# A change to a kernel

A Trainium2 kernel in raw Bass. Each change is traced through the code before it is run; then its result is given, and at the end why.

## The inputs

The reference program's inputs, by name, type and shape:

~~~text
x: float32 [1, 2048, 256]
ctx_1024: float32 [1, 1601, 256]
mask_BxSxS2_ik1: int32 [1, 2048, 1601]
L0_attn_W_in: float32 [256, 1024]
L0_attn_conv_w: float32 [512, 4]
L0_attn_conv_b: float32 [512]
L0_attn_W_x: float32 [512, 32]
L0_attn_W_dt: float32 [16, 512]
L0_attn_b_dt: float32 [512]
L0_attn_A_log: float32 [512, 16]
L0_attn_D: float32 [512]
L0_attn_W_out: float32 [512, 256]
L0_xattn_Wq: float32 [256, 256]
L0_xattn_bq: float32 [256]
L0_xattn_Wk: float32 [256, 256]
L0_xattn_bk: float32 [256]
L0_xattn_Wv: float32 [256, 256]
L0_xattn_bv: float32 [256]
L0_ffn_router_w: float32 [256, 16]
L0_ffn_router_bias: float32 [16]
L0_ffn_expert_gate_w: float32 [15, 256, 128]
L0_ffn_expert_up_w: float32 [15, 256, 128]
L0_ffn_expert_down_w: float32 [15, 128, 256]
L0_ffn_conv_w: float32 [128, 256, 3]
L0_ffn_shared_up_w: float32 [256, 128]
L0_ffn_shared_down_w: float32 [128, 256]
~~~

## The kernel

This version passes the check below. Parts that the changes do not touch are left out, as marked.

~~~python
import concourse.bass as bass
from concourse import mybir
from contextlib import ExitStack
F32 = mybir.dt.float32
F32R = mybir.dt.float32r
I32 = mybir.dt.int32
U32 = mybir.dt.uint32
ALU = mybir.AluOpType
ACT = mybir.ActivationFunctionType
AXX = mybir.AxisListType.X
ds = bass.ds
P = 128
BANK = 512
SEQ = 2048
DM = 256
KE = DM // P
NT = SEQ // P
EPS = 1e-5
DI = 512
KM = DI // P
NS = 16
NTAP = 4
CH = BANK
CHT = CH // P
NQ = SEQ // CH
QC = P // 32
NG = NS // QC
TILES = KM * NG * QC
STEPS = KM * NG
PE_LAST = 58
NB, NDA, NDT, NH = 8, 5, 5, 3
SHIFT = 20
PE_XNT, PE_X, PE_C = 1, (5, 6, 15, 17), (8, 12, 19, 23)
PE_PROJ, PE_Z, PE_XS, PE_BR, PE_V = (27, 28, 30, 31), (33, 34, 36, 37), 42, (45, 46, 49, 50), (52, 53, 58, 60)
ACT_NORM, ACT_XT, ACT_X, ACT_C, ACT_SILU = -2, 7, (11, 12, 21, 23), (16, 20, 27, 31), 33
ACT_Z, ACT_XS, ACT_BR, ACT_V, ACT_ZS = (39, 40, 42, 43), 49, (52, 53, 56, 57), (58, 60, 64, 66), 76
ACT_Z0, ACT_ZS0 = (2, 3, 5, 6), 12
DVE_MOM, DVE_RES, DVE_DT, DVE_NEXT = -18, (29, 30, 32, 33), (56, 58, 62, 64), 40
PREPS = 18
PE_PREP, ACT_PREP = [34 + 2 * n for n in range(PREPS)], [41 + 2 * n for n in range(PREPS)]
POOL_RSTD, POOL_U = -8, (65, 67, 71, 73)
SLOTS = range(-20, 80)
def front_time(q, k):
    return 4 + k * 3 // 5 if q == 1 else TILES * (q - 1) - SHIFT + k
def front_slots(t, first=1):
    return [(q, k) for q in range(first, NQ + 1) for k in SLOTS if front_time(q, k) == t and (q > 1 or k >= 0)]
SK = 1601
KC = (SK + P - 1) // P
SKP = KC * P
SKE = SK + SK % 2
NEG = -1.0e10
SCALE = 1.0 / 16.0
NE = 16
NX = NE - 1
FI = 128
KS = 3
NCH = SEQ // BANK
WE = 2 * KE * FI + DM
BF16 = mybir.dt.bfloat16
ROW = DM + 2
NTILE = 46
NPAIR = NTILE // 2
XT, YT = 4, 3
YB, HALF = 4, 2
AWAY = 1.0e6
STRIDE = SEQ + P
ZERO_AT = (3, 5, 7, 9)
FILLS = 1 + len(ZERO_AT)
LOGIT_STEP, RANK_STEP = 6, 8
ACT_EXPERTS, ACT_PADS = (9, 10, 11, 12, 13, 14), 7
def chain(eng, sem, base):
    n = [0]
    def link(ins):
        n[0] += 1
        ins.then_inc(sem, 1)
        eng.wait_ge(sem, base + n[0])
    return link, n
def scan_block(nc, x, w, x_res, shared, following, load_next, clear_next, make_pad, ident, power, ps):
    with ExitStack() as ctx:
        def sb(name, shape, dt=F32, stack=ctx):
            return stack.enter_context(nc.sbuf_tensor(name, shape, dt))
        def sem(name):
            return ctx.enter_context(nc.semaphore(name))
# ... lines 84 to 109 left out
        b_in = sb("b_in", [P, NB, CH])
        h = sb("h", [P, NH * QC, CH])
        dt, u = dt_u[:, :, 0, :], dt_u[:, :, 1, :]
        dt_rep, u_rep = rep[:, :, :, 0, :], rep[:, :, :, 1, :]
        psF = ps[:, 0:2 * BANK].rearrange("p (s n) -> p s n", s=2)
        psY = ps[:, 2 * BANK:3 * BANK]
        psA = ps[:, 3 * BANK:8 * BANK].rearrange("p (s n) -> p s n", s=NDA)
        psL = [psF[:, 0, 0:DM], psF[:, 1, 0:DM]] + [psA[:, t % NDA, 0:DM] for t in (TILES * NQ - 5, TILES * NQ - 4)]
        x_in, x_rest, s_win, s_small, s_zero, s_alog = sem("x_in"), sem("x_rest"), [sem("w_x_in"), sem("w_z_in")], sem("small_in"), sem("zeroed"), sem("alog_in")
        pick_ready, diag_ready = sem("pick_ready"), sem("diag_ready")
        s_conv, s_wout = sem("conv_in"), sem("w_out_in")
        ident_ok = sem("ident_ok")
        a_exp, consts_ready = sem("a_exp"), sem("consts_ready")
        dve_link, act_link = sem("dve_link"), sem("act_link")
        mv_ready, rstd_ready = sem("mv_ready"), sem("rstd_ready")
        shift_ready = sem("shift_ready")
        xn_ready, xnT_ps, xnT_ready = sem("xn_ready"), sem("xnT_ps"), sem("xnT_ready")
        x_ps, x_evac, c_ps, c_evac, z_ps, z_evac = sem("x_ps"), sem("x_evac"), sem("c_ps"), sem("c_evac"), sem("z_ps"), sem("z_evac")
        tap_done, conv_done, xc_ready, zs_ready = sem("tap_done"), sem("conv_done"), sem("xc_ready"), sem("zs_ready")
        xs_ps, xs_ready, br_ps, br_ready = sem("xs_ps"), sem("xs_ready"), sem("br_ps"), sem("br_ready")
        exp_v, neg_abs, v_ps, v_evac, sp_ready, dt_ready, u_ready = sem("exp_v"), sem("neg_abs_ready"), sem("v_ps"), sem("v_evac"), sem("sp_ready"), sem("dt_ready"), sem("u_ready")
        rep_in = [[sem(f"rep_in{i}_{j}") for j in range(QC)] for i in range(2)]
        b_ready, exp_ready, scanned = sem("b_ready"), sem("exp_ready"), sem("scanned")
        saved, skipped, summed, gated = sem("saved"), sem("skipped"), sem("summed"), sem("gated")
        proj_ps, x1_done = sem("proj_ps"), sem("x1_done")
        next_moments, next_pow, prep_ps, prep_done = sem("next_moments"), sem("next_pow"), sem("prep_ps"), sem("prep_done")
        C_COLS = [(k, a, min(a + BANK, SKP)) for a in range(0, SKP, BANK) for k in range(KE)]
        C_FIRST, QK, FOLD, V_FIRST = 1, 1 + len(C_COLS), 2 + len(C_COLS), 3 + len(C_COLS)
        rep_pool = sem("rep_pool")
        def rep_sem(n, j):
            return rep_pool if n == 0 and j == QC - 1 else rep_in[n % 2][j]
        def rep_count(n, j):
            return (n // 2 + (0 if j == QC - 1 and n % 2 == 0 and n else 1)) * QC * 16
        def spread(eng, n, j):
            for r in range(QC):
                eng.dma_start(rep[32 * r:32 * r + 32, n % 2, j, :, :],
                              dt_u[32 * j:32 * j + 32, n % NDT, :, :]).then_inc(rep_sem(n, j), 16)
        block = ctx.enter_context(nc.Block())
        @block.sync
        def _(sp_):
            xv = x[0].rearrange("(n p) d -> p n d", p=P)
            sp_.dma_start(x_res[:, 0:CHT, :], xv[:, 0:CHT, :]).then_inc(x_in, 16)
            sp_.dma_start(w_in[:, :, 0:DI], w["W_in"][:, 0:DI].rearrange("(k p) n -> p k n", p=P)).then_inc(s_win[0], 16)
            sp_.dma_start(conv_w[:, :, :], w["conv_w"].rearrange("(m p) k -> p m k", p=P)).then_inc(s_conv, 16)
            sp_.dma_start(conv_b[:, :], w["conv_b"].rearrange("(m p) -> p m", p=P), allow_slow_non_contiguous=True).then_inc(s_conv, 16)
            for q in range(QC):
                sp_.dma_start(a_log[32 * q:32 * q + 32, :, :],
                              w["A_log"].rearrange("(b p) n -> p b n", p=32)).then_inc(s_alog, 16)
            sp_.dma_start(d_skip[:, :], w["D"].rearrange("(m p) -> p m", p=P), allow_slow_non_contiguous=True).then_inc(s_small, 16)
            sp_.dma_start(w_x[:, :, :], w["W_x"].rearrange("(m p) n -> p m n", p=P)).then_inc(s_small, 16)
            sp_.wait_ge(s_zero, 1)
            for m in range(KM):
                sp_.dma_start(w_dt[32 * m:32 * m + NS, :], w["W_dt"]).then_inc(s_small, 16)
            sp_.dma_start(b_dt[:, :], w["b_dt"].rearrange("(m p) -> p m", p=P), allow_slow_non_contiguous=True).then_inc(s_small, 16)
            sp_.dma_start(w_in[:, :, DI:], w["W_in"][:, DI:].rearrange("(k p) n -> p k n", p=P)).then_inc(s_win[1], 16)
            sp_.dma_start(x_res[:, CHT:, :], xv[:, CHT:, :]).then_inc(x_rest, 16)
# ... lines 166 to 178 left out
        def _(pool):
# ... lines 180 to 182 left out
            pool.memset(eps[:, :], EPS)
            pool.memset(ident[:, :], 0.0).then_inc(ident_ok, 1)
            pool.wait_ge(ident_ok, 1)
            pool.affine_select(out=ident[:, :], in_=ident[:, :], compare_op=ALU.not_equal, fill=1.0, base=0,
                               pattern=[[-1, P]], channel_multiplier=1).then_inc(ident_ok, 1)
            def inverse_deviation(q):
                pool.wait_ge(mv_ready, q + 1)
                pool.wait_ge(xn_ready, q)
                pool.tensor_tensor(rstd[:, :], mv[:, :, 1], eps[:, :], ALU.add).then_inc(rstd_ready, 1)
                pool.wait_ge(rstd_ready, 2 * q + 1)
                pool.tensor_tensor(rstd[:, :], rstd[:, :], power[:, 0:CHT], ALU.pow).then_inc(rstd_ready, 1)
                if q >= 2:
                    pool.wait_ge(rstd_ready, 2 * (q + 1))
                    pool.tensor_tensor(shift[:, :], mv[:, :, 0], rstd[:, :], ALU.mult).then_inc(shift_ready, 1)
                    pool.wait_ge(shift_ready, 2 * q - 3)
                    pool.tensor_scalar(shift[:, :], shift[:, :], -1.0, None, ALU.mult).then_inc(shift_ready, 1)
# ... lines 199 to 213 left out
            for t in range(TILES * NQ):
# ... lines 215 to 228 left out
                for c, k in front_slots(t):
                    if k == POOL_RSTD and 2 <= c < NQ:
                        inverse_deviation(c)
                    if k in POOL_U and c < NQ:
                        i = KM * c + POOL_U.index(k)
                        pool.wait_ge(dt_ready, i + 1)
                        pool.tensor_tensor(u[:, i % NDT, :], dt[:, i % NDT, :], xc[c % 2][:, i % KM, :], ALU.mult).then_inc(u_ready, 1)
            pool.wait_ge(next_moments, 1)
            pool.tensor_tensor(next_rstd[:, 0:2], next_mv[:, 0:2, 1], eps[:, 0:2], ALU.add).then_inc(next_pow, 1)
            pool.wait_ge(next_pow, 1)
            pool.tensor_tensor(next_rstd[:, 0:2], next_rstd[:, 0:2], power[:, 0:2], ALU.pow)
        @block.scalar
        def _(act):
            link, _n = chain(act, act_link, 0)
            def evac_x(q, m):
                act.wait_ge(x_ps, KM * q + m + 1)
                act.activation(xp[:, m, NTAP - 1:], psF[:, m % 2, :], ACT.Copy).then_inc(x_evac, 1)
            def evac_z(q, m):
                if q >= 2:
                    act.wait_ge(proj_ps, CHT * (q - 1))
                act.wait_ge(z_ps, KM * q + m + 1)
                act.activation(zs[q % 2][:, m, :], psF[:, m % 2, :], ACT.Copy).then_inc(z_evac, 1)
            def evac_b(q, g):
                act.wait_ge(br_ps, NG * q + g + 1)
                if q >= 2:
                    act.wait_ge(b_ready, TILES * (q - 1))
                act.activation(b_rep[q % 2][:, g, :], psF[:, (g + 1) % 2, :], ACT.Copy).then_inc(br_ready, 1)
            def silu_z(q):
                act.wait_ge(z_evac, KM * (q + 1))
                act.activation(zs[q % 2][:, :, :], zs[q % 2][:, :, :], ACT.Silu).then_inc(zs_ready, 1)
                act.preload_act_table_set("natural_log_exp_and_others")
            def front(q, k):
# ... lines 261 to 267 left out
                if k == ACT_XT:
                    act.wait_ge(xnT_ps, q + 1)
                    act.wait_ge(z_ps, KM * q)
                    act.activation(xnT[:, :, :], psF, ACT.Copy).then_inc(xnT_ready, 1)
                    act.wait_ge(conv_done, KM)
                    act.wait_ge(c_ps, KM * (q - 1))
# ... lines 274 to 276 left out
                if k in ACT_C:
                    m = ACT_C.index(k)
                    act.wait_ge(c_ps, KM * (q - 1) + m + 1)
                    if q >= 2:
                        act.wait_ge(skipped, KM * (q - 1))
                    act.activation(xc[q % 2][:, m, :], psF[:, m % 2, :], ACT.Identity, bias=conv_b[:, m:m + 1]).then_inc(c_evac, 1)
                if k in ACT_Z:
                    evac_z(q, ACT_Z.index(k))
                if k == ACT_SILU:
                    act.wait_ge(c_evac, KM * q)
                    act.activation(xc[q % 2][:, :, :], xc[q % 2][:, :, :], ACT.Silu).then_inc(xc_ready, KM)
                    act.preload_act_table_set("natural_log_exp_and_others")
                if k == ACT_ZS:
                    silu_z(q)
                if k == ACT_XS:
                    act.wait_ge(xs_ps, q + 1)
                    act.wait_ge(br_ps, NG * q)
                    act.activation(xs[:, :], psF[:, 0, :], ACT.Copy).then_inc(xs_ready, 1)
                if k in ACT_V:
                    m = ACT_V.index(k)
                    n = KM * q + m
                    act.wait_ge(v_ps, n + 1)
                    act.activation(dt[:, n % NDT, :], psF[:, (m + 1) % 2, :], ACT.Abs, bias=b_dt[:, m:m + 1]).then_inc(v_evac, 1)
                    act.activation(psF[:, (m + 1) % 2, :], psF[:, (m + 1) % 2, :], ACT.Relu, bias=b_dt[:, m:m + 1])
                    act.wait_ge(v_evac, n + 1)
                    act.activation(dt[:, n % NDT, :], dt[:, n % NDT, :], ACT.Exp, scale=-1.0).then_inc(exp_v, 1)
                    act.wait_ge(exp_v, n + 1)
                    act.activation(dt[:, n % NDT, :], dt[:, n % NDT, :], ACT.Ln, bias=1.0).then_inc(sp_ready, 1)
                if k in ACT_BR:
                    evac_b(q, ACT_BR.index(k))
            def prepare(n):
                if n == 0:
                    act.wait_ge(proj_ps, CHT * (NQ - 1))
                    act.wait_ge(b_ready, TILES * (NQ - 1))
                act.wait_ge(prep_ps, n + 1)
                src = psF[:, n % 2, :]
                if n == 0:
                    dst = wvT[:, :, :].rearrange("p k n -> p (k n)")
                elif n < QK:
                    k, a, b = C_COLS[n - C_FIRST]
                    src, dst = src[:, 0:b - a], c_all[:, k, a:b]
                elif n == QK:
                    dst = wqk[:, :, :].rearrange("p k n -> p (k n)")
                elif n == FOLD:
                    src, dst = src[:, 0:1 + DM + KE], fold[:, 0:1 + DM + KE]
                else:
                    a = 2 * (n - V_FIRST)
                    b = min(a + 2, KC)
                    src, dst = src[:, 0:(b - a) * DM], v_all[:, a:b, :].rearrange("p c n -> p (c n)")
                act.activation(dst, src, ACT.Copy).then_inc(prep_done, 1)
            act.preload_act_table_set("natural_log_exp_and_others")
            act.wait_ge(xnT_ps, 1)
            act.activation(xnT[:, :, :], psF, ACT.Copy).then_inc(xnT_ready, 1)
            act.wait_ge(s_alog, 16 * QC)
            act.activation(a_log[:, :, :], a_log[:, :, :], ACT.Exp).then_inc(a_exp, 1)
# ... lines 332 to 340 left out
            act.wait_ge(xs_ps, 1)
            act.activation(xs[:, :], psF[:, 0, :], ACT.Copy).then_inc(xs_ready, 1)
            act.preload_act_table_set("natural_log_exp_and_others")
            for m in range(KM):
                act.wait_ge(neg_abs, m + 1)
                act.activation(u[:, m, :], u[:, m, :], ACT.Exp).then_inc(exp_v, 1)
                act.wait_ge(exp_v, m + 1)
                act.activation(u[:, m, :], u[:, m, :], ACT.Ln, bias=1.0).then_inc(sp_ready, 1)
                if m % 2:
                    evac_b(0, m - 1)
                    evac_b(0, m)
            act.wait_ge(consts_ready, 1)
            for t in range(TILES * NQ):
# ... lines 354 to 362 left out
                if t % QC == 0 and 0 <= e < STEPS * (NQ - 1):
                    act.activation(hlast[:, QC * (e % STEPS):QC * (e % STEPS) + QC],
                                   h[:, QC * (e % NH):QC * (e % NH) + QC, CH - 1], ACT.Copy).then_inc(saved, 1)
                if t in ACT_Z0:
                    evac_z(0, ACT_Z0.index(t))
# ... lines 368 to 375 left out
        def _(dve):
            link, _n = chain(dve, dve_link, 0)
            def moments(q):
                dve.wait_ge(x_in if q == 0 else x_rest, 16)
                dve.wait_ge(xn_ready, q)
                for t in range(CHT):
                    last = dve.bn_stats(stats[:, t, :], x_res[:, q * CHT + t, :])
                link(last)
                for t in range(CHT):
                    last = dve.bn_aggr(mv[:, t, :], stats[:, t, :])
                last.then_inc(mv_ready, 1)
            def normalize(q):
                dve.wait_ge(rstd_ready, 2 * (q + 1))
                dve.wait_ge(xnT_ps, q)
                for t in range(CHT):
                    last = dve.tensor_scalar(xn[:, t, :], x_res[:, q * CHT + t, :],
                                             mv[:, t, 0:1], rstd[:, t:t + 1], ALU.subtract, ALU.mult)
                last.then_inc(xn_ready, 1)
            def residual(t, out):
                row = x_res[:, t, :]
                dve.wait_ge(proj_ps, t + 1)
                dve.tensor_tensor(row, out, row, ALU.add).then_inc(x1_done, 1)
            def step_and_input(m):
                dve.wait_ge(sp_ready, m + 1)
                dve.scalar_tensor_tensor(dt[:, m, :], dt[:, m, :], 0.0, u[:, m, :], ALU.max, ALU.add).then_inc(dt_ready, 1)
                dve.wait_ge(dt_ready, m + 1)
                dve.tensor_tensor(u[:, m, :], dt[:, m, :], xc[0][:, m, :], ALU.mult).then_inc(u_ready, 1)
            def gate(n):
                q, m = n // KM, n % KM
                dve.wait_ge(summed, NG * (n + 1))
                dve.wait_ge(zs_ready, q + 1)
                dve.tensor_tensor(zs[q % 2][:, m, :], psY, zs[q % 2][:, m, :], ALU.mult).then_inc(gated, 1)
# ... lines 408 to 431 left out
            for m in range(KM):
                dve.wait_ge(v_ps, m + 1)
                dve.tensor_scalar(dt[:, m, :], psF[:, (m + 1) % 2, :], b_dt[:, m:m + 1], None, ALU.add).then_inc(v_evac, 1)
                dve.wait_ge(v_evac, m + 1)
                dve.scalar_tensor_tensor(u[:, m, :], dt[:, m, :], -1.0, dt[:, m, :], ALU.mult, ALU.min).then_inc(neg_abs, 1)
                if m % 2:
                    step_and_input(m - 1)
                    step_and_input(m)
            normalize(1)
            for t in range(TILES * NQ):
                q, k, s, j = t // TILES, t % TILES, t // QC, t % QC
                if j == 0 and s >= NH:
                    dve.wait_ge(summed, s - NH + 1)
                    if s - NH < STEPS * (NQ - 1):
                        dve.wait_ge(saved, s - NH + 1)
                dve.wait_ge(b_ready, t + 1)
                dve.wait_ge(exp_ready, t + 1)
                dve.tensor_tensor_scan(h[:, QC * (s % NH) + j, :], psA[:, t % NDA, :], b_in[:, t % NB, :],
                                       hlast[:, k:k + 1], ALU.mult, ALU.add).then_inc(scanned, 1)
                if t % 16 == 2 and t > 16:
                    gate(t // 16 - 1)
                for c, f in front_slots(t, 2):
                    if f in DVE_RES:
                        i = DVE_RES.index(f)
                        residual(CHT * (c - 2) + i, psF[:, i % 2, 0:DM])
                    if f == DVE_MOM and c < NQ:
                        moments(c)
                for c, f in front_slots(t):
                    if f in DVE_DT and c < NQ:
                        i = DVE_DT.index(f)
                        d = dt[:, (KM * c + i) % NDT, :]
                        dve.wait_ge(sp_ready, KM * c + i + 1)
                        dve.tensor_tensor(d, psF[:, (i + 1) % 2, :], d, ALU.add).then_inc(dt_ready, 1)
                if q == NQ - 1 and k == DVE_NEXT:
                    dve.wait_ge(x1_done, NT - CHT)
                    for i in range(2):
                        last = dve.bn_stats(next_stats[:, i, :], x_res[:, i, :])
                    link(last)
                    for i in range(2):
                        last = dve.bn_aggr(next_mv[:, i, :], next_stats[:, i, :])
                    last.then_inc(next_moments, 1)
            gate(KM * NQ - 1)
            for t in range(CHT):
                residual(CHT * (NQ - 1) + t, psL[t])
        @block.tensor
        def _(pe):
            def normal(q):
                pe.wait_ge(xn_ready, q + 1)
                for t in range(CHT):
                    for n in range(KE):
                        last = pe.transpose(psF[:, n, t * P:(t + 1) * P], xn[:, t, n * P:(n + 1) * P], ident[:, :])
                last.then_inc(xnT_ps, 1)
            def w_in_product(m, part):
                for n in range(KE):
                    last = pe.matmul(psF[:, m % 2, :], w_in[:, n, part * DI + m * P:part * DI + (m + 1) * P], xnT[:, n, :],
                                     start=(n == 0), stop=(n == KE - 1))
                return last
            def x_part(q, m):
                pe.wait_ge(xnT_ready, q + 1)
                if m >= 2 and q:
                    pe.wait_ge(c_evac, KM * (q - 1) + m - 1)
                elif m >= 2:
                    pe.wait_ge(x_evac, m - 1)
                w_in_product(m, 0).then_inc(x_ps, 1)
            def convolve(q, m):
                pe.wait_ge(x_evac, KM * q + m + 1)
                for n in range(NTAP):
                    last = pe.matmul(psF[:, m % 2, :], conv_d[:, m, n, :], xp[:, m, n:n + CH], start=(n == 0), stop=(n == NTAP - 1))
                last.then_inc(c_ps, 1)
            def project(q, t):
                pe.wait_ge(gated, KM * (q + 1))
                pe.wait_ge(s_wout, 16)
                for m in range(KM):
                    last = pe.matmul(psF[:, t % 2, 0:DM], zs[q % 2][:, m, t * P:(t + 1) * P], w_out[:, m, :],
                                     start=(m == 0), stop=(m == KM - 1))
                last.then_inc(proj_ps, 1)
            def last_project(t, blocks):
                for m in blocks:
                    last = pe.matmul(psL[t], zs[(NQ - 1) % 2][:, m, t * P:(t + 1) * P], w_out[:, m, :],
                                     start=(m == 0), stop=(m == KM - 1))
                return last
            def small_product(q):
                pe.wait_ge(xc_ready, KM * (q + 1))
                for m in range(KM):
                    last = pe.matmul(psF[32 * m:32 * m + 32, 0, :], w_x[:, m, :], xc[q % 2][:, m, :],
                                     start=True, stop=True)
                last.then_inc(xs_ps, 1)
            def step_size(q, m):
                pe.wait_ge(xs_ready, q + 1)
                if m >= 2 and q:
                    pe.wait_ge(dt_ready, KM * q + m - 1)
                elif q:
                    pe.wait_ge(br_ready, NG * q + m + 3)
                pe.matmul(psF[:, (m + 1) % 2, :], w_dt[:, m * P:(m + 1) * P], xs[:, :], start=True, stop=True).then_inc(v_ps, 1)
            def spread_b(q, g):
                if g >= 2 and q:
                    pe.wait_ge(br_ready, NG * q + g - 1)
                pe.matmul(psF[:, (g + 1) % 2, :], pick_b[:, QC * g:QC * g + QC, :].rearrange("p n d -> p (n d)"), xs[:, :],
                          start=True, stop=True).then_inc(br_ps, 1)
            def front(q, k):
                if k in PE_PROJ and q >= 2:
                    t = PE_PROJ.index(k)
                    if q == NQ:
                        pe.wait_ge(dt_ready, KM * NQ)
                    elif t < 2:
                        pe.wait_ge(c_evac, KM * (q - 1) + 3 + t)
                    if t >= 2:
                        pe.wait_ge(x1_done, CHT * (q - 2) + t - 1)
                    project(q - 2, t)
                if q == NQ:
                    if k in PE_PREP:
                        prepare(PE_PREP.index(k))
                    return
                if k == PE_XNT:
                    pe.wait_ge(dt_ready, KM * q)
                    pe.wait_ge(z_evac, KM * q)
                    normal(q)
                if k in PE_X:
                    x_part(q, PE_X.index(k))
                if k in PE_C:
                    if q == 1:
                        pe.wait_ge(diag_ready, 1)
                    convolve(q, PE_C.index(k))
                if k in PE_Z:
                    m = PE_Z.index(k)
                    if m >= 2:
                        pe.wait_ge(z_evac, KM * q + m - 1)
                    elif q >= 2:
                        pe.wait_ge(x1_done, CHT * (q - 2) + 3 + m)
                    else:
                        pe.wait_ge(c_evac, 3 + m)
                    w_in_product(m, 1).then_inc(z_ps, 1)
                if k == PE_XS:
                    pe.wait_ge(z_evac, KM * q + 3)
                    small_product(q)
                if k in PE_V:
                    step_size(q, PE_V.index(k))
                if k in PE_BR:
                    if k == PE_BR[0]:
                        pe.wait_ge(xs_ready, q + 1)
                        pe.wait_ge(z_evac, KM * q + 4)
                    spread_b(q, PE_BR.index(k))
            def prepare(n):
                if n == 0:
                    pe.wait_ge(x1_done, CHT * (NQ - 1))
                    pe.wait_ge(w_here, 48)
                if n >= 2:
                    pe.wait_ge(prep_done, n - 1)
                out = psF[:, n % 2, :]
                if n == 0:
                    for k in range(KE):
                        for a in range(KE):
                            last = pe.transpose(out[:, k * DM + a * P:k * DM + (a + 1) * P], w_raw[:, 2, a, k * P:(k + 1) * P], ident[:, :])
                elif n < QK:
                    if n == C_FIRST:
                        pe.wait_ge(c_here, 32)
                    k, a, b = C_COLS[n - C_FIRST]
                    for c in range(a // P, b // P):
                        last = pe.transpose(out[:, c * P - a:(c + 1) * P - a], c_raw[:, c, k * P:(k + 1) * P], ident[:, :])
                elif n == QK:
                    for k in range(KE):
                        for a in range(KE):
                            last = pe.matmul(out[:, k * DM:(k + 1) * DM], w_raw[:, 0, a, k * P:(k + 1) * P], w_raw[:, 1, a, :],
                                             start=(a == 0), stop=(a == KE - 1))
                elif n == FOLD:
                    pe.wait_ge(b_here, 48)
                    for a in range(KE):
                        pe.matmul(out[:, 0:DM], bk[:, a:a + 1].to_broadcast([P, P]), w_raw[:, 0, a, :], start=(a == 0), stop=(a == KE - 1))
                    for a in range(KE):
                        pe.matmul(out[:, DM:DM + 1], bk[:, a:a + 1].to_broadcast([P, P]), bq[:, a:a + 1], start=(a == 0), stop=(a == KE - 1))
                    for m in range(KE):
                        for a in range(KE):
                            last = pe.matmul(out[:, DM + 1 + m:DM + 2 + m], w_raw[:, 1, a, m * P:(m + 1) * P], bq[:, a:a + 1],
                                             start=(a == 0), stop=(a == KE - 1))
                else:
                    if n == V_FIRST:
                        pe.wait_ge(prep_done, QK)
                    a = 2 * (n - V_FIRST)
                    for c in range(a, min(a + 2, KC)):
                        for k in range(KE):
                            last = pe.matmul(out[:, (c - a) * DM:(c - a + 1) * DM], c_all[:, k, c * P:(c + 1) * P], wvT[:, k, :],
                                             start=(k == 0), stop=(k == KE - 1))
                last.then_inc(prep_ps, 1)
            def add_states(s):
                n, g = s // NG, s % NG
                if g == 0:
                    if n:
                        pe.wait_ge(gated, n)
                    pe.matmul(psY, skip_d[:, n % KM, :], xc[n // KM % 2][:, n % KM, :], start=True, stop=False).then_inc(skipped, 1)
                pe.wait_ge(scanned, QC * (s + 1))
                for j in range(QC):
                    last = pe.matmul(psY[32 * j:32 * j + 32, :], pick[:, :], h[:, QC * (s % NH) + j, :],
                                     start=False, stop=(g == NG - 1))
                last.then_inc(summed, 1)
# ... lines 626 to 653 left out
            for t in range(TILES * NQ):
# ... lines 655 to 659 left out
                if q == NQ - 1 and k == PE_LAST:
                    pe.wait_ge(x1_done, CHT * q)
                    pe.wait_ge(prep_done, PREPS)
                    pe.wait_ge(gated, KM * q + KM - 1)
# ... lines 664 to 670 left out
            for i in range(CHT):
                last_project(i, (KM - 1,)).then_inc(proj_ps, 1)
def attend_and_route(nc, ins, w, x_res, stats, keep, shared, late, tail_bufs, loaded, ident, scratch, ps, out):
    GRP = [(g * 4, min(g * 4 + 4, KC)) for g in range((KC + 3) // 4)]
    NGRP = len(GRP)
    SPLIT = [(0, 2 * BANK), (2 * BANK, SK)]
    KCOL = [(a * P, min(b * P, SKP)) for a, b in GRP]
    SCOL = [(n * BANK, min((n + 1) * BANK, SKE)) for n in range(NGRP)]
    with ExitStack() as ctx:
        def sb(name, shape, dt=F32, stack=ctx):
            return stack.enter_context(nc.sbuf_tensor(name, shape, dt))
        def sem(name):
            return ctx.enter_context(nc.semaphore(name))
# ... lines 684 to 757 left out
        def on(i, d):
            return 0 <= i + d < NT
        def chunk_at(i, after):
            c, r = divmod(i - after, CHT)
            return c if r == 0 and 0 <= c < NCH - 1 else None
        yv = y_dram.rearrange("(t p k) d -> p t (k d)", p=P, k=2)
        def load_y(eng, h):
            if h >= YB:
                eng.wait_ge(o_ready, HALF * (h - YB + 1))
            eng.dma_start(yb[:, h % YB, :, :], yv[:, HALF * h:HALF * (h + 1), :]).then_inc(yb_in[h % YB], 16)
        def store(eng, h):
            eng.wait_ge(o_ready, HALF * (h + 1))
            eng.dma_start(out[0, h * HALF * P:(h + 1) * HALF * P, :].rearrange("(n p) d -> p n d", p=P),
                          x_res[:, HALF * h:HALF * (h + 1), :]).then_inc(stored, 16)
        def load_expert(eng, e):
            n = KE * FI
            both = w_all[:, e, 0:2 * n].rearrange("p (k o n) -> p o k n", k=KE, o=2)
            for i, name in enumerate(("expert_gate_w", "expert_up_w")):
                eng.dma_start(both[:, i, :, :], w[name][e, :, :].rearrange("(k p) n -> p k n", p=P)).then_inc(w_exp_in, 16)
            eng.dma_start(w_all[:, e, 2 * n:], w["expert_down_w"][e, :, :]).then_inc(w_exp_in, 16)
        def write_pad(eng, e):
            row = eng.value_load(pad_row[0:1, e:e + 1], min_val=0, max_val=NX * STRIDE - P)
            eng.dma_start(xs_dram[ds(row, P), :], pad[:, :]).then_inc(pads_in, 16)
# ... lines 781 to 783 left out
            def load_mask(i):
                if on(i, 0):
                    if i >= 2:
                        sp_.wait_ge(masked, 2 * (i - 1))
                    sp_.dma_start(mask_sb[:, i % 2, :], mask[0, ds(i * P, P), :]).then_inc(mask_in[i % 2], 16)
# ... lines 789 to 823 left out
        def _(pool):
# ... lines 825 to 835 left out
            pool.iota(xn3[:, :, DM:DM + 1].rearrange("p t a -> p (t a)"), pattern=[[2 * P, NT]], base=0, channel_multiplier=2,
                      allow_small_or_imprecise_dtypes=True).then_inc(consts_made, 1)
            pool.wait_ge(b_in, 48)
            for par in range(2):
                pool.memset(pr[:, par, SK:], 0.0).then_inc(pad_zero, 1)
            def scatter(c, r):
                pool.wait_ge(pos_ready, c + 1)
                for k in range(2):
                    t = CHT * c + r
                    pool.indirect_dma_start(xs_dram[:, :], bass.IndirectOffsetOnAxis(ap=pos[:, t, k:k + 1], axis=0), xn3[:, t, :], None,
                                            bounds_check=NX * STRIDE - 1, oob_is_err=False).then_inc(rows_in, 16)
            def step(i):
                if on(i, 0):
                    if i >= 1:
                        pool.wait_ge(exp_done, i)
                    pool.wait_ge(xn2_ready, i + 1)
                    pool.tensor_tensor(x_res[:, i, :], x_res[:, i, :], bv[:, :], ALU.add).then_inc(bv_added, 1)
                if on(i, 1):
                    pool.memset(sc[:, (i + 1) % 2, :], NEG / SCALE).then_inc(filled, 1)
                if on(i, -2):
                    par = i % 2
                    pool.wait_ge(mv3, i - 1)
                    pool.tensor_tensor(rstd3s[:, par:par + 1], mv3s[:, par, 1:2], eps[:, :], ALU.add).then_inc(rstd3, 1)
                    pool.wait_ge(rstd3, 2 * (i - 2) + 1)
                    pool.tensor_tensor(rstd3s[:, par:par + 1], rstd3s[:, par:par + 1], powers[:, 0:1], ALU.pow).then_inc(rstd3, 1)
                if on(i, 3) and i >= -1:
                    pool.wait_ge(mv2, i + 2)
                    pool.tensor_tensor(rstd[:, i + 3:i + 4], mv[:, i + 3, 1:2], eps[:, :], ALU.add).then_inc(rstd2, 1)
                    pool.wait_ge(rstd2, 2 * (i + 2))
                    pool.tensor_tensor(rstd[:, i + 3:i + 4], rstd[:, i + 3:i + 4], powers[:, 0:1], ALU.pow).then_inc(rstd2, 1)
# ... lines 866 to 873 left out
            for s in range(NPAIR):
                pool.wait_ge(yt_ready, s + 1)
                pool.wait_ge(yrow_ready, s + 1)
                for a in range(2):
                    pool.indirect_dma_start(y_dram[:, :], bass.IndirectOffsetOnAxis(ap=yrow[:, 2 * s + a:2 * s + a + 1], axis=0),
                                            yt[:, s % YT, a, :], None,
                                            bounds_check=2 * SEQ - 1, oob_is_err=False).then_inc(y_out[s % YT], 16)
        @block.scalar
        def _(act):
            def p_high(i, first, last):
                if on(i, -1):
                    for g in range(first, last):
                        a, b = GRP[g]
                        act.wait_ge(pt_ps, NGRP * (i - 1) + g + 1)
                        act.activation(p_hi[:, (i - 1) % 2, a:b, :], psP[g % 2][:, 0:(b - a) * P], ACT.Copy).then_inc(pthi_ready, 1)
            def x3_copy(t):
                act.wait_ge(x3_ps, t + 1)
                act.activation(x3[:, :, ds(t * P + KS - 1, P)], psA[:, 0:KE * P].rearrange("p (k n) -> p k n", k=KE),
                               ACT.Copy).then_inc(x3_ready, 1)
            def route_exp(c):
                act.wait_ge(ex_in, c + 1)
                act.activation(ex[:, :, :], ex[:, :, :], ACT.Exp).then_inc(ex_out, 1)
            def step(i):
# ... lines 897 to 902 left out
                if on(i, 1):
                    act.wait_ge(xq_ps, i + 2)
                    act.activation(xqT[:, :, :], psA[:, 0:KE * P].rearrange("p (k n) -> p k n", k=KE), ACT.Copy).then_inc(xq_ready, 1)
                    act.wait_ge(q_ps, i + 2)
                    if i >= 1:
# ... lines 908 to 912 left out
                    act.wait_ge(q_ready, i + 2)
                    act.activation(q_hi[:, (i + 1) % 2, :, :], q[:, (i + 1) % 2, :, :], ACT.Copy).then_inc(qhi_ready, 1)
                if on(i, 0):
                    par = i % 2
# ... lines 917 to 935 left out
            def context_high(g):
                a, b = KCOL[g]
                act.activation(c_hi[:, :, a:b], c_all[:, :, a:b], ACT.Copy).then_inc(chi_ready, 1)
            context_high(0)
            step(-1)
            for g in range(1, NGRP):
                context_high(g)
            for a, b in GRP:
                act.activation(v_hi[:, a:b, :], v_all[:, a:b, :], ACT.Copy).then_inc(vhi_ready, 1)
            for i in range(NT + 2):
                step(i)
            def silu(c):
                act.wait_ge(gate_ps, c + 1)
                if c >= 2:
                    act.wait_ge(t1_ready, c - 1)
                act.activation(sg[:, c % 2, :], bank[c % 2], ACT.Silu).then_inc(sg_ready, 1)
# ... lines 952 to 964 left out
            def tile_step(s):
                if s < NPAIR:
                    act.wait_ge(xT_ps, s + 1)
                    if s >= 2:
                        act.wait_ge(gu_ps, s - 1)
                    act.activation(xT[:, s % 2, :], psX[s % 2], ACT.Copy).then_inc(xT_ready, 1)
                if 0 <= s - 1 < NPAIR:
                    i = s - 1
# ... lines 973 to 976 left out
                if 0 <= s - 3 < NPAIR:
# ... lines 978 to 981 left out
                    if i >= YT:
                        act.wait_ge(y_out[i % YT], 32 * (i // YT))
                    act.activation(yt[:, i % YT, :, :], psY[i % 2].rearrange("p (a n) -> p a n", a=2), ACT.Copy).then_inc(yt_ready, 1)
            for s in range(NPAIR + 3):
                tile_step(s)
# ... lines 987 to 997 left out
            def moments(t):
                dve.bn_stats(stats2[:, t % 2, :], x_res[:, t, :]).then_inc(dve_link, 1)
                dve.wait_ge(dve_link, 2 * t - 3)
                dve.bn_aggr(mv[:, t, :], stats2[:, t % 2, :]).then_inc(mv2, 1)
            x2_link = xn3_ready
            def p_low(i, first, last):
                if on(i, -1):
                    for g in range(first, last):
                        a, b = GRP[g]
                        dve.wait_ge(pthi_ready, NGRP * (i - 1) + g + 1)
                        dve.tensor_tensor(p_lo[:, (i - 1) % 2, a:b, :], psP[g % 2][:, 0:(b - a) * P],
                                          p_hi[:, (i - 1) % 2, a:b, :].bitcast(F32), ALU.subtract).then_inc(ptlo_ready, 1)
            def route_logits(c):
                dve.wait_ge(lg_ps, c + 1)
                if c == 0:
                    dve.wait_ge(r_in, 32)
                dve.tensor_tensor(lg[:, :, :], psR[:, 0:CHT * NE].rearrange("p (t e) -> p t e", t=CHT),
                                  r_b[:, :].unsqueeze(1).to_broadcast([P, CHT, NE]), ALU.add).then_inc(lg_read, 1)
                dve.wait_ge(lg_read, c + 1)
# ... lines 1017 to 1048 left out
            def route_rank(c):
                dve.wait_ge(rank_ps, c + 1)
                link(dve.tensor_tensor(val[:, :, :], psR[:, 0:CHT * NE].rearrange("p (t e) -> p t e", t=CHT),
                                       base[:, :].unsqueeze(1).to_broadcast([P, CHT, NE]), ALU.add))
                dve.tensor_tensor(base[:, :], psR[:, CHT * NE:(CHT + 1) * NE], base[:, :], ALU.add).then_inc(rank_read, 1)
                dve.wait_ge(rank_read, c + 1)
            def route_rows(c):
                for k in range(2):
                    last = dve.tensor_tensor(hot[:, :, k, :], hot[:, :, k, :], val[:, :, :], ALU.mult)
                link(last)
                link(dve.reduce_sum(posf[:, :, :], hot[:, :, :, :], AXX))
                dve.tensor_copy(pos[:, CHT * c:CHT * (c + 1), :], posf[:, :, :]).then_inc(pos_ready, 1)
# ... lines 1061 to 1074 left out
            def conv_copy(k):
                dve.wait_ge(cv_ps, k + 1)
                dve.tensor_copy(cv[:, :, k, :], cv_src[k]).then_inc(cv_ready, 1)
# ... lines 1078 to 1142 left out
            def context_low(g):
                a, b = KCOL[g]
                dve.wait_ge(chi_ready, g + 1)
                if g == NGRP - 1:
                    dve.tensor_copy(c_end[:, :, :], c_all[:, :, SCOL[-1][0]:SCOL[-1][1]]).then_inc(clo_ready, 1)
                    dve.wait_ge(clo_ready, NGRP)
                dve.tensor_tensor(c_lo[:, :, a:b], c_all[:, :, a:b], c_hi[:, :, a:b].bitcast(F32), ALU.subtract).then_inc(clo_ready, 1)
# ... lines 1150 to 1159 left out
            def gated(c):
                dve.wait_ge(up_ps, c + 1)
                dve.wait_ge(sg_ready, c + 1)
                if c >= 2:
                    dve.wait_ge(down_ps, c - 1)
                dve.tensor_tensor(t1[:, c % 2, :], sg[:, c % 2, :], bank[2 + c % 2], ALU.mult).then_inc(t1_ready, 1)
            def shared_add(c):
                dve.wait_ge(down_ps, c + 1)
                for r in range(2):
                    rows = x_res[:, CHT * c + 2 * r:CHT * c + 2 * r + 2, :]
                    last = dve.tensor_tensor(rows, bank[6 + r].rearrange("p (n d) -> p n d", n=2), rows, ALU.add)
                last.then_inc(shared_added, 1)
# ... lines 1172 to 1186 left out
            def same(t):
                last = dve.scalar_tensor_tensor(x_res[:, t, :], xn3[:, t, 0:DM], w_same[:, t:t + 1], x_res[:, t, :],
                                                ALU.mult, ALU.add)
                if t == NT - 1:
                    link(last)
# ... lines 1192 to 1229 left out
            def products(out, stat, mov, first, last):
                for n, (a, b) in enumerate(((0, 0), (0, 1), (1, 0))):
                    mm = pe.matmul(out, stat[a], mov[b], start=first and n == 0, stop=last and n == 2)
                return mm
# ... lines 1234 to 1268 left out
            def x3_transposed(t):
                pe.wait_ge(xn3_ready, 3 * (t + 1))
                if t >= 1:
                    pe.wait_ge(x3_ready, t)
                for k in range(KE):
                    last = pe.transpose(psA[:, k * P:(k + 1) * P], xn3[:, t, k * P:(k + 1) * P], ident[:, :])
                last.then_inc(x3_ps, 1)
            def logits(c):
                pe.wait_ge(x3_ready, CHT * (c + 1))
                if c == 0:
                    pe.wait_ge(r_in, 32)
                for t in range(CHT):
                    cols = slice(KS - 1 + (CHT * c + t) * P, KS - 1 + (CHT * c + t + 1) * P)
                    parts = list(range(KE))
                    for n_, k in enumerate(parts):
                        last = pe.matmul(psR[:, t * NE:(t + 1) * NE], x3[:, k, cols], r_w_raw[:, k, :],
                                         start=(n_ == 0), stop=(n_ == len(parts) - 1))
                last.then_inc(lg_ps, 1)
            def ranks(c):
                if c == 0:
                    pe.wait_ge(consts_made, 2)
                pe.wait_ge(many_ready, c + 1)
                rank = psR[:, 0:(CHT + 1) * NE]
                pe.matmul(rank[:, 0:CHT * NE], lower[:, :], many[:, :, :].rearrange("p t e -> p (t e)"), start=True, stop=False, skip_group_check=True)
                for t in range(CHT):
                    last = pe.matmul(rank[:, (t + 1) * NE:].rearrange("p (t e) -> p t e", e=NE), ones_b[:, :],
                                     many[:, t:t + 1, :].to_broadcast([P, CHT - t, NE]), start=False, stop=(t == CHT - 1), skip_group_check=True)
                last.then_inc(rank_ps, 1)
            def conv_transposed():
                pe.wait_ge(shared_in, 48)
                for k in range(KE):
                    for tap in range(KS):
                        last = pe.transpose(cv_src[k][:, tap, :], cv_raw[:, k * P:(k + 1) * P, tap], ident[:, :])
                    last.then_inc(cv_ps, 1)
# ... lines 1303 to 1350 left out
            def gate(c):
                todo = [(tap, k) for tap in range(KS) for k in range(KE)]
                if c >= 2:
                    pe.wait_ge(sg_ready, c - 1)
                for n_, (tap, k) in enumerate(todo):
                    cols = slice(c * BANK + tap, (c + 1) * BANK + tap)
                    last = pe.matmul(bank[c % 2], cv[:, tap, k, :], x3[:, k, cols], start=(n_ == 0), stop=(n_ == len(todo) - 1))
                last.then_inc(gate_ps, 1)
            def up(c):
                if c >= 2:
                    pe.wait_ge(t1_ready, c - 1)
                for k in range(KE):
                    cols = slice(KS - 1 + c * BANK, KS - 1 + (c + 1) * BANK)
                    last = pe.matmul(bank[2 + c % 2], sh_raw[:, k * FI:(k + 1) * FI], x3[:, k, cols], start=(k == 0), stop=(k == KE - 1))
                last.then_inc(up_ps, 1)
            def down(c):
                pe.wait_ge(t1_ready, c + 1)
                if c:
                    pe.wait_ge(shared_added, c)
                for t in range(CHT):
                    rows = slice(t * P, (t + 1) * P)
                    last = pe.matmul(bank[6 + t // 2][:, t % 2 * DM:(t % 2 + 1) * DM], t1[:, c % 2, rows], sh_raw[:, KE * FI:], start=True, stop=True)
                last.then_inc(down_ps, 1)
# ... lines 1374 to 1393 left out
            def expert(j):
                return pe.value_load(tab_e[0:1, j:j + 1], min_val=0, max_val=NX - 1)
# ... lines 1396 to 1445 left out
def decoder_layer(nc, ins, out):
    def part(prefix):
        return {k[len(prefix):]: v for k, v in ins.items() if k.startswith(prefix)}
    w_attn, w_xattn, w_ffn = part("L0_attn_"), part("L0_xattn_"), part("L0_ffn_")
    context = ins["ctx_1024"]
    with ExitStack() as keep:
        def sb(name, shape, dt=F32, stack=keep):
            return stack.enter_context(nc.sbuf_tensor(name, shape, dt))
        def sem(name):
            return keep.enter_context(nc.semaphore(name))
        x_res = sb("x_res", [P, NT, DM])
        ident = sb("ident", [P, P])
        power = sb("power", [P, CHT])
        mv2, rstd2 = sb("attn_mv", [P, NT, 2]), sb("attn_rstd", [P, NT])
        ps = keep.enter_context(nc.psum_tensor("ps", [P, 8 * BANK], F32))
# ... lines 1461 to 1486 left out
        def clear_context(pool):
            pool.memset(c_raw[:, KC - 1, :], 0.0).then_inc(c_zero, 1)
        def load_context(sp_):
            for n, name in enumerate(("Wq", "Wk", "Wv")):
                sp_.dma_start(w_qkv_raw[:, n, :, :], w_xattn[name].rearrange("(k p) e -> p k e", p=P)).then_inc(w_qkv_in, 16)
            sp_.wait_ge(c_zero, 1)
            sp_.dma_start(c_raw[:, 0:KC - 1, :], context[0, 0:(KC - 1) * P, :].rearrange("(n p) d -> p n d", p=P)).then_inc(c_in, 16)
            sp_.dma_start(c_raw[0:SK - (KC - 1) * P, KC - 1, :], context[0, (KC - 1) * P:, :]).then_inc(c_in, 16)
            for t, name in ((bq, "bq"), (bk, "bk")):
                sp_.dma_start(t[:, :], w_xattn[name].rearrange("(k p) -> p k", p=P), allow_slow_non_contiguous=True).then_inc(b_in, 16)
            sp_.dma_start(bv[:, :], w_xattn["bv"].rearrange("(a n) -> a n", a=1).to_broadcast([P, DM])).then_inc(b_in, 16)
        xs_dram = nc.dram_tensor("rows_by_expert", (NX * STRIDE + P, ROW), F32).ap()
        y_dram = nc.dram_tensor("rows_by_token", (2 * SEQ, DM), F32).ap()
        pad_made, r_in = sem("pad_made"), sem("r_in")
        def make_pad(pool):
            pool.memset(pad[:, 0:DM], 0.0)
            pool.memset(pad[:, DM:DM + 1], AWAY)
            pool.memset(pad[:, DM + 1:ROW], -1.0).then_inc(pad_made, 1)
        def load_router(sp_):
            sp_.dma_start(r_w[:, :, :], w_ffn["router_w"].rearrange("(k p) n -> p k n", p=P)).then_inc(r_in, 16)
            sp_.dma_start(r_b[:, :], w_ffn["router_bias"].rearrange("(a n) -> a n", a=1).to_broadcast([P, NE])).then_inc(r_in, 16)
        def load_next(sp_):
            load_context(sp_)
            load_router(sp_)
# ... lines 1511 to 1523 left out
def kernel(**inputs):
# ... lines 1525 to 1530 left out
    for name, value in inputs.items():
        a = _np.ascontiguousarray(value)
        arrays[f"in_{name}_dram"] = a
        ins[name] = nc.dram_tensor(f"in_{name}_dram", a.shape, _mybir.dt.from_np(a.dtype), kind="ExternalInput").ap()
    out = nc.dram_tensor("out_0_dram", (1, SEQ, DM), F32, kind="ExternalOutput").ap()
# ... lines 1536 to 1539 left out
~~~

## The check

Each version is built for the chip and then run in the instruction-level simulator with its race detector on. The run must end, and the outputs must be finite and agree with the reference within bounds. A version can fail by a data race, a semaphore race, a deadlock, NaN or inf, wrong values, a read of memory that it has not written, or a refusal by the build. The simulator fills memory that was never written with NaN and refuses most reads of bytes that still belong to an earlier tile.

## Change 1, to the kernel above

~~~diff
--- before.py
+++ after.py
@@ -31,14 +31,16 @@
 NB, NDA, NDT, NH = 8, 5, 5, 3
 SHIFT = 20
 PE_XNT, PE_X, PE_C = 1, (5, 6, 15, 17), (8, 12, 19, 23)
-PE_PROJ, PE_Z, PE_XS, PE_BR, PE_V = (27, 28, 30, 31), (33, 34, 36, 37), 42, (45, 46, 49, 50), (52, 53, 58, 60)
+PE_PROJ, PE_Z, PE_XS, PE_BR, PE_V = (27, 28, 30, 31), (33, 34, 36, 37), 42, (45, 46, 48, 49), (51, 52, 57, 58)
+PE_SUM = (55, 57, 62, 64)
 ACT_NORM, ACT_XT, ACT_X, ACT_C, ACT_SILU = -2, 7, (11, 12, 21, 23), (16, 20, 27, 31), 33
-ACT_Z, ACT_XS, ACT_BR, ACT_V, ACT_ZS = (39, 40, 42, 43), 49, (52, 53, 56, 57), (58, 60, 64, 66), 76
+ACT_Z, ACT_XS, ACT_BR, ACT_V, ACT_ZS = (39, 40, 42, 43), 49, (51, 52, 54, 55), (57, 59, 64, 66), 76
+ACT_DT = (61, 63, 68, 70)
 ACT_Z0, ACT_ZS0 = (2, 3, 5, 6), 12
-DVE_MOM, DVE_RES, DVE_DT, DVE_NEXT = -18, (29, 30, 32, 33), (56, 58, 62, 64), 40
+DVE_MOM, DVE_RES, DVE_NEXT = -18, (29, 30, 32, 33), 40
 PREPS = 18
 PE_PREP, ACT_PREP = [34 + 2 * n for n in range(PREPS)], [41 + 2 * n for n in range(PREPS)]
-POOL_RSTD, POOL_U = -8, (65, 67, 71, 73)
+POOL_RSTD, POOL_U = -8, (66, 68, 74, 76)
 SLOTS = range(-20, 80)
 def front_time(q, k):
     return 4 + k * 3 // 5 if q == 1 else TILES * (q - 1) - SHIFT + k
@@ -131,7 +133,7 @@
         rep_in = [[sem(f"rep_in{i}_{j}") for j in range(QC)] for i in range(2)]
         b_ready, exp_ready, scanned = sem("b_ready"), sem("exp_ready"), sem("scanned")
         saved, skipped, summed, gated = sem("saved"), sem("skipped"), sem("summed"), sem("gated")
-        proj_ps, x1_done = sem("proj_ps"), sem("x1_done")
+        proj_ps, x1_done, dt_ps = sem("proj_ps"), sem("x1_done"), sem("dt_ps")
         next_moments, next_pow, prep_ps, prep_done = sem("next_moments"), sem("next_pow"), sem("prep_ps"), sem("prep_done")
         C_COLS = [(k, a, min(a + BANK, SKP)) for a in range(0, SKP, BANK) for k in range(KE)]
         C_FIRST, QK, FOLD, V_FIRST = 1, 1 + len(C_COLS), 2 + len(C_COLS), 3 + len(C_COLS)
@@ -302,6 +304,11 @@
                     act.activation(dt[:, n % NDT, :], dt[:, n % NDT, :], ACT.Exp, scale=-1.0).then_inc(exp_v, 1)
                     act.wait_ge(exp_v, n + 1)
                     act.activation(dt[:, n % NDT, :], dt[:, n % NDT, :], ACT.Ln, bias=1.0).then_inc(sp_ready, 1)
+                if k in ACT_DT:
+                    m = ACT_DT.index(k)
+                    n = KM * q + m
+                    act.wait_ge(dt_ps, n - KM + 1)
+                    act.activation(dt[:, n % NDT, :], psF[:, (m + 1) % 2, :], ACT.Copy).then_inc(dt_ready, 1)
                 if k in ACT_BR:
                     evac_b(q, ACT_BR.index(k))
             def prepare(n):
@@ -456,12 +463,6 @@
                         residual(CHT * (c - 2) + i, psF[:, i % 2, 0:DM])
                     if f == DVE_MOM and c < NQ:
                         moments(c)
-                for c, f in front_slots(t):
-                    if f in DVE_DT and c < NQ:
-                        i = DVE_DT.index(f)
-                        d = dt[:, (KM * c + i) % NDT, :]
-                        dve.wait_ge(sp_ready, KM * c + i + 1)
-                        dve.tensor_tensor(d, psF[:, (i + 1) % 2, :], d, ALU.add).then_inc(dt_ready, 1)
                 if q == NQ - 1 and k == DVE_NEXT:
                     dve.wait_ge(x1_done, NT - CHT)
                     for i in range(2):
@@ -564,6 +565,12 @@
                 if k == PE_XS:
                     pe.wait_ge(z_evac, KM * q + 3)
                     small_product(q)
+                if k in PE_SUM:
+                    m = PE_SUM.index(k)
+                    n = KM * q + m
+                    pe.wait_ge(sp_ready, n + 1)
+                    pe.matmul(psF[:, (m + 1) % 2, :], ident[:, :], dt[:, n % NDT, :], start=False, stop=True,
+                              skip_group_check=True).then_inc(dt_ps, 1)
                 if k in PE_V:
                     step_size(q, PE_V.index(k))
                 if k in PE_BR:
~~~

### Trace

1. The diff, hunk by hunk.
- Constants: `PE_BR` goes to (45,46,48,49) and `PE_V` to (51,52,57,58), with new `PE_SUM` (55,57,62,64). `ACT_BR` goes to (51,52,54,55) and `ACT_V` to (57,59,64,66), with new `ACT_DT` (61,63,68,70). `DVE_DT` is deleted and `POOL_U` goes to (66,68,74,76).
- Semaphores: new `dt_ps`.
- ScalarE `front`: a Copy from `psF[:, (m + 1) % 2, :]` into `dt[:, n % NDT, :]`, which increments `dt_ready`.
- VectorE: the add of `psF` and `dt` is removed, with its wait on `sp_ready` and its increment of `dt_ready`.
- TensorE `front`: a matmul of `ident` with `dt` into the same bank, `start=False`, incrementing `dt_ps`.

2. Arithmetic. `step_size` leaves v in bank (m+1)%2 with `start=True`. ScalarE writes |v+b| to `dt`, then Relu(v+b) in place in PSUM, then Exp and Ln on `dt`. The old add gave relu + ln(1+exp(-|.|)). The new matmul computes ident.T @ dt = dt and should add it to the Relu values. Does it add or overwrite? The Trainium skill's PSUM page says that ScalarE writes neither set nor clear the written bits, and that a matmul without the first flag accumulates where the bit is set. The v matmul covers 128 partitions and 512 columns, so every bit of the bank is set, provided no other `start=True` comes between.

3. TensorE order for one q: V0 (51, bank 1), V1 (52, bank 0), SUM0 (55, bank 1), SUM1 (57, bank 0), V2 (57, bank 1), V3 (58, bank 0), SUM2 (62, bank 1), SUM3 (64, bank 0). At slot 57 the `PE_SUM` branch stands before the `PE_V` branch, so SUM1 precedes V2. For q=1, `front_time` gives t = 34, 35, 37, 38, 38, 38, 41, 42, and `front_slots` keeps k ascending. The next writer of both banks is `normal(q+1)` at slot 1, which is slot 65 of q (for q=1, t=45). `add_states` uses `psY`, another bank. No clear falls between a V and its SUM.

4. Is Relu finished before SUM? Relu has no increment of its own. Exp and Ln follow it on ScalarE, and SUM does `pe.wait_ge(sp_ready, n + 1)`, raised by Ln. The skill gives ScalarE as strict FIFO. Ln raises `sp_ready` after `exp_v` has been waited for, and Relu stands before both. The removed VectorE read of the same bank had that wait and no other.

5. Reuse of the banks. DT(m) waits `dt_ps >= n - KM + 1`: for q=1, m=0, n=4, that is 1; for q=3, m=3, n=15, that is 12, the total number of SUMs. V2 waits `dt_ready >= KM*q+1` and V3 `KM*q+2`, now raised by the ScalarE reads DT0 and DT1. V0 waits `br_ready >= 4q+3`, the evacuation of g=2 from bank 1; V1 waits 4q+4, g=3 from bank 0. `normal(q)` waits `dt_ready >= KM*q`, and at q=NQ `project` waits for 16. Each writer follows the last reader of its bank.

6. `dt` buffer. DT overwrites the operand of SUM; `dt_ps` is raised by SUM itself, so the read is over. Ln's write precedes it through `sp_ready`. Could Abs, one slot earlier for m=0 and 1, hit `dt` slot n-5 while the spread DMA still reads it? For q=2, V0 is at t=64-20+57=101 and n-5=3, whose tiles end at 63. V1 is at t=103, n-5=4, tiles 64 to 79. For q=1, V1 is at t=39, n=5 over chunk 0, tiles up to 15. Those chunks' replicas were consumed by ScalarE long before. V2 and V3 keep their slots. The exact exp waits lie in the left-out lines of the ScalarE loop.

7. `dt_ready` now has two incrementing engines: VectorE for 1 to 4 (`step_and_input`) and ScalarE for 5 to 16. Can a ScalarE increment meet a VectorE one? The first ScalarE increment waits for `dt_ps` 1. TensorE reaches that SUM only after `normal(1)`, which waits `dt_ready >= 4`. So all four VectorE increments have landed. The later ones are in ScalarE program order. Closed.

8. Deadlock. The cross waits that look ahead: TensorE 48 needs ScalarE 51; 49 needs 52; 51 needs 54; 52 needs 55; 55 needs 57; V2 at 57 needs DT0 at 61; V3 at 58 needs DT1 at 63; 62 needs 64; 64 needs 66; slot 65 (`normal(q+1)`) needs DT3 at 70. The needs of ScalarE on TensorE go backward: 61 needs 55, 63 needs 57, 68 needs 62, 70 needs 64. The largest lead is 5 tiles.

9. Can ScalarE run 5 tiles past a blocked TensorE? Slot 65 is tile 45 of the chunk and slot 70 is tile 50. `psA` has 5 buffers, so an exp of tile 50 needs a scan of tile 45. That scan is in step 11 and needs `summed` for steps up to 8, tiles up to 35, which TensorE at 45 should have issued. VectorE's `gate` at tile 50 (t % 16 == 2) needs steps through tile 47, which the blocked TensorE may not have summed. However, that gate follows the scan of tile 50, beyond what ScalarE needs unless exp is issued more than 5 tiles ahead. For V3 at tile 38, ScalarE must reach 43, needing scan 38, in step 9, so `summed` up to step 6; the gate at 34 needs tiles up to 31. The exact lag of `add_states` is in left-out lines; the margin is about ten tiles.

10. GpSimd: U0 at slot 66 waits for DT0 at 61, U1 68 for 63, U2 74 for 68, U3 76 for 70, all earlier in time. U3 at tile 56 leaves 8 tiles before the next chunk begins at 64, and U3's chunk itself is used 48 tiles later. U0 moves from tile 45 to 46. `evac_b` waits `b_ready >= TILES*(q-1)` at tile 31, far past it.

11. At q=NQ, would DT fire? TensorE returns before `PE_SUM`. ScalarE's guard is left out, but `ACT_V` stands in the same body directly above and would equally wait for a `v_ps` beyond 16, so the guard must stop both.

12. Legality. TensorE reads `ident` and `dt` from SBUF, K=128, M=128, N=512 fp32, one bank. ScalarE may read PSUM and write SBUF. `skip_group_check=True` is already used for `start=False` matmuls in `ranks`. `ident` is F32; the declaration of `dt_u` is left out, and `sb` defaults to F32. `ident` was complete before `normal(0)`. Copy needs no particular table, since the skill says that copy is in every set.

13. Removed VectorE block: its wait on `sp_ready` served only its own read. Residuals wait for `proj_ps` themselves, and no printed line uses `DVE_DT` again.

14. Weighing. No certain fault was found. The riskiest access is the accumulating matmul onto Relu data written by ScalarE; bits set by the `start=True` product and `pe.wait_ge(sp_ready, n + 1)` close it. The remaining doubt is the 5-tile lead at slot 65 and the left-out declaration of `dt_u`. The forecast is that the version passes.

Verdict before the run: it passes the check (chance of passing: 86 in 100).

### Result

The version passed the check. It also gave the right result on a Trainium2 chip.

## Why change 1 passed

A near version deadlocked:

~~~text
DeadlockException: Deadlock detected!
simulate(): machine quiescent with 6 timeline(s) still parked — deadlock:
  Core 0: PE waits for ACT, ACT waits for PE.
  Core 0: PE is stuck at I-3330 (EventSemaphore, just before kernel.py:483): dt_ready (Sem147) is 11 and must be >= 12. ACT I-1353 (Activation, kernel.py:311) would add 1, but comes 8 instructions after I-1341, where ACT is stuck; 4 more instructions would add to it.
  Core 0: ACT is stuck at I-1341 (EventSemaphore, just before kernel.py:273): xnT_ps (Sem126) is 3 and must be >= 4. PE I-3338 (Matmult, kernel.py:483) would add 1, but comes 8 instructions after I-3330, where PE is stuck.
[cut]
~~~

From that version to this one:

~~~diff
--- before.py
+++ after.py
@@ -32,14 +32,14 @@
 SHIFT = 20
 PE_XNT, PE_X, PE_C = 1, (5, 6, 15, 17), (8, 12, 19, 23)
-PE_PROJ, PE_Z, PE_XS, PE_BR, PE_V = (27, 28, 30, 31), (33, 34, 36, 37), 42, (45, 46, 49, 50), (52, 53, 60, 62)
-PE_SUM = (56, 58, 65, 67)
+PE_PROJ, PE_Z, PE_XS, PE_BR, PE_V = (27, 28, 30, 31), (33, 34, 36, 37), 42, (45, 46, 48, 49), (51, 52, 57, 58)
+PE_SUM = (55, 57, 62, 64)
 ACT_NORM, ACT_XT, ACT_X, ACT_C, ACT_SILU = -2, 7, (11, 12, 21, 23), (16, 20, 27, 31), 33
-ACT_Z, ACT_XS, ACT_BR, ACT_V, ACT_ZS = (39, 40, 42, 43), 49, (52, 53, 56, 57), (58, 60, 67, 69), 76
-ACT_DT = (62, 64, 71, 73)
+ACT_Z, ACT_XS, ACT_BR, ACT_V, ACT_ZS = (39, 40, 42, 43), 49, (51, 52, 54, 55), (57, 59, 64, 66), 76
+ACT_DT = (61, 63, 68, 70)
 ACT_Z0, ACT_ZS0 = (2, 3, 5, 6), 12
 DVE_MOM, DVE_RES, DVE_NEXT = -18, (29, 30, 32, 33), 40
 PREPS = 18
 PE_PREP, ACT_PREP = [34 + 2 * n for n in range(PREPS)], [41 + 2 * n for n in range(PREPS)]
-POOL_RSTD, POOL_U = -8, (67, 69, 76, 78)
+POOL_RSTD, POOL_U = -8, (66, 68, 74, 76)
 SLOTS = range(-20, 80)
 def front_time(q, k):
@@ -566,6 +566,4 @@
                     pe.wait_ge(z_evac, KM * q + 3)
                     small_product(q)
-                if k in PE_V:
-                    step_size(q, PE_V.index(k))
                 if k in PE_SUM:
                     m = PE_SUM.index(k)
@@ -574,4 +572,6 @@
                     pe.matmul(psF[:, (m + 1) % 2, :], ident[:, :], dt[:, n % NDT, :], start=False, stop=True,
                               skip_group_check=True).then_inc(dt_ps, 1)
+                if k in PE_V:
+                    step_size(q, PE_V.index(k))
                 if k in PE_BR:
                     if k == PE_BR[0]:
~~~

The tightest place is the hand-over to the next chunk. In `front`, `pe.wait_ge(dt_ready, KM * q)` stands before the call `normal(q)`, and the last increment now needs TensorE's own `dt_ps`, then a ScalarE Copy. For a chunk q >= 2, slot 1 of the next chunk is slot 65 of this one, and `ACT_XT` (7) is slot 71. Two strict limits follow from program order in the code. The last sum must be issued before the next chunk's `normal`, at slot 65, and the last Copy before its `ACT_XT`, at slot 71. Here they stand at 64 and 70, so each clears by one slot.

The near version had `PE_SUM` (56, 58, 65, 67) and `ACT_DT` (62, 64, 71, 73). The last sum, at 67, stood behind `normal`, and the last Copy, at 73, behind the `xnT_ps` wait. The message shows this: TensorE needs `dt_ready` 12 and has 11, while ScalarE needs `xnT_ps` 4 and has 3. The missing Copy, I-1353, comes after the stuck I-1341. The `dt_ready` value 12 belongs to q=2. For q=1 the compressed times put that sum at t=44, before 45, and the Copy at 47, before 51.

The sum itself adds because of the written bits set by the `start=True` product, and it follows Relu through `sp_ready` and the strict FIFO that the Trainium skill gives ScalarE.

The trace in hindsight. The forecast was right. Step 8 decided it with "64 needs 66; slot 65 (`normal(q+1)`) needs DT3 at 70". It never placed `ACT_XT` at slot 71, the wait that trapped ScalarE in the near version, and its list also omits 57 needing 59 and 45 needing 49. Its largest lead of 5 stands.

Step 3, "slot 1, which is slot 65 of q (for q=1, t=45)": slot 65 of q=1 is t=43, and t=45 is slot 1 of q=2. Nor is `normal(q+1)` the next writer for q=3: at q=NQ TensorE returns before `PE_XNT`, so the next writer is `project`, as step 5 says.

Step 9, "the margin is about ten tiles": its own gate at tile 34 needs sums through tile 31, which is 7 tiles behind a TensorE blocked at 38.

Steps 6, 9, 11 and 12 leaned on left-out lines. The pass settles for the simulator the lead, the ScalarE guard at q=NQ and the type of `dt_u`.

To carry over. When work that frees a buffer moves to other in-order engines, place each new instruction against the next round's waits on both queues, after converting slots of adjacent rounds to one time axis.
